# A change to a kernel

A Trainium2 kernel in Tile for eight cores. Each change is traced through the code before it is run; then its result is given, and at the end why.

## The inputs

From the reference program:

~~~python
kernel_name = 'mk_cond_resid_d2_seqx_r2_dbef81'
~~~

The reference program's inputs, by name, type and shape, before any split over the cores:

~~~text
x: bfloat16 [8, 512, 1024]
cond_2048: bfloat16 [8, 1024]
L0_cond_Wq: bfloat16 [16, 512, 32]
L0_cond_Wk: bfloat16 [16, 512, 32]
L0_cond_Wv: bfloat16 [16, 512, 32]
L0_cond_Wo: bfloat16 [512, 512]
L1_cond_coupling: bfloat16 [1024, 1024]
L1_cond_bias: bfloat16 [1024]
~~~

## The kernel

This version passes the check below.

~~~python
from contextlib import ExitStack
import numpy as np
import concourse.bass as bass
from concourse import mybir
from concourse.masks import make_identity
F32 = mybir.dt.float32
F16 = mybir.dt.float16
BF = mybir.dt.bfloat16
ALU = mybir.AluOpType
ACTF = mybir.ActivationFunctionType
AX = mybir.AxisListType
P = 128
H = 0.01
EPS = 0.08
AL = 0.7
BE = 0.8
NB = 8
WC = 32
WF = 64
T_STEPS = 512
NF = T_STEPS // WF
BIAS = {
    ("G16", 0, 0): -172.4, ("G16", 1, 0): -603.3, ("PA", 0, 0): -79.4, ("PA", 1, 0): -101.8,
    ("Q0", 0, 0): 141.2, ("Q0", 1, 0): -37.9, ("Q0p", 0, 0): -93.7, ("Q0p", 1, 0): -151.3,
    ("Q2", 0, 0): 302.9, ("Q2", 1, 0): 58.4, ("R", 0, 0): 29.7, ("R", 0, 1): 265.8, ("R", 0, 2): 427.7,
    ("R", 1, 0): -393.0, ("R", 1, 1): 52.6, ("R", 1, 2): 167.2, ("R", 2, 0): -220.5, ("R", 2, 1): -235.0,
    ("R", 2, 2): 292.5, ("R", 3, 0): 147.9, ("R", 3, 1): 20.2, ("R", 3, 2): -238.3, ("Rc", 0, 0): 96.8,
    ("Rc", 1, 0): -360.1, ("S", 0, 0): -66.0, ("S", 0, 1): -282.4, ("S", 0, 2): 152.7, ("S", 0, 3): -212.7,
    ("T33", 0, 0): 162.1, ("T33", 1, 0): -262.5, ("Tf0", 0, 0): 286.8, ("Tf0", 1, 0): -247.4,
    ("Tf0", 2, 0): 6.2, ("Tf0", 3, 0): -56.5, ("Tfh0", 0, 0): -272.8, ("Tfh0", 1, 0): 47.8,
    ("Tfh0", 2, 0): 69.7, ("Tfh0", 3, 0): -145.5, ("Tfh1", 0, 0): 172.2, ("Tfh1", 1, 0): 128.2,
    ("Tfh1", 2, 0): 183.4, ("Tfh1", 3, 0): 59.4, ("Tm", 0, 0): 90.0, ("Tm", 1, 0): 78.2, ("a0", 0, 0): 202.3,
    ("a0", 1, 0): -28.1, ("a2", 0, 0): 177.3, ("a2", 1, 0): -144.8, ("af", 0, 0): -67.9,
    ("afh", 0, 0): 409.9, ("am", 0, 0): -301.7, ("amh", 0, 0): -312.9, ("b0", 0, 0): -448.8,
    ("b0", 1, 0): 213.9, ("b0i", 0, 0): -366.9, ("b0i", 1, 0): 131.9, ("b2", 0, 0): -40.3,
    ("b2", 0, 1): 332.7, ("b2", 1, 0): -18.4, ("b2", 1, 1): -381.6, ("c16", 0, 0): 139.1,
    ("c16", 1, 0): 228.2, ("co", 0, 0): 35.7, ("co", 0, 1): -48.5, ("dG", 0, 0): 572.8, ("dG", 1, 0): -221.8,
    ("dq", 0, 0): -166.1, ("dq", 0, 1): -343.2, ("dq", 1, 0): -235.6, ("dq", 1, 1): -192.4,
    ("e16", 0, 0): 201.6, ("e16", 1, 0): 244.6, ("ee", 0, 0): 19.9, ("ee", 1, 0): 252.7,
    ("ee0", 0, 0): 203.7, ("ee0", 1, 0): 23.7, ("every", 0, 0): 181.3, ("g", 0, 0): -4.6,
    ("g", 1, 0): -295.7, ("k00", 0, 0): 54.1, ("k0h0", 0, 0): 305.3, ("k0h1", 0, 0): -195.6,
    ("k10", 0, 0): -245.4, ("k1h0", 0, 0): -515.3, ("k1h1", 0, 0): -391.7, ("k20", 0, 0): -162.8,
    ("k2h0", 0, 0): 230.1, ("k2h1", 0, 0): -162.2, ("k3", 0, 0): -396.7, ("k3h", 0, 0): -125.3,
    ("m_", 0, 0): 16.6, ("m_", 1, 0): 470.7, ("m_", 1, 1): 122.8, ("mf", 0, 0): -66.3, ("mf", 1, 0): 2.4,
    ("mf", 2, 0): -118.1, ("mf", 3, 0): -92.8, ("mfh", 0, 0): 45.7, ("mfh", 1, 0): -176.7,
    ("mfh", 2, 0): 175.7, ("mfh", 3, 0): -230.0, ("mine", 0, 0): 241.2, ("mu", 0, 0): 113.8,
    ("mu", 1, 0): 537.0, ("out", 0, 0): 231.8, ("pin", 0, 0): 25.6, ("pin", 1, 0): 236.1,
    ("po", 0, 0): 276.9, ("q16", 0, 0): 223.3, ("q16", 0, 1): 294.8, ("q4b", 0, 0): 84.4,
    ("q4bh", 0, 0): 262.8, ("qF", 0, 0): 201.0, ("qF", 0, 1): 313.1, ("qFh", 0, 0): 96.2,
    ("qFh", 0, 1): 322.0, ("qc", 0, 0): 428.7, ("qh", 0, 0): -5.8, ("qhh", 0, 0): -268.2,
    ("qs0", 1, 0): -152.9, ("qs0", 2, 0): -445.8, ("qs0", 3, 0): -2.1, ("qsh0", 2, 0): -226.7,
    ("qsh0", 3, 0): -357.0, ("qsh1", 1, 0): -98.1, ("qsh1", 2, 0): -153.2, ("qsh1", 3, 0): 167.7,
    ("r16", 0, 0): -56.2, ("r16", 0, 1): -299.1, ("rh", 0, 0): 119.2, ("rhh", 0, 0): -182.7,
    ("rm", 0, 0): -113.5, ("rm", 1, 0): -260.3, ("sq", 0, 0): -356.5, ("sq", 1, 0): -73.6,
    ("sq0", 0, 0): -65.4, ("sq0", 1, 0): -102.4, ("sqf", 0, 0): -96.3, ("sqf", 1, 0): -128.7,
    ("sqf", 2, 0): -282.2, ("sqf", 3, 0): 259.0, ("sqfh", 0, 0): 257.0, ("sqfh", 1, 0): 60.2,
    ("sqfh", 2, 0): -42.7, ("sqfh", 3, 0): 8.2, ("t", 0, 0): 20.5, ("t", 1, 0): -19.0, ("tA", 0, 0): -249.6,
    ("tA", 1, 0): 58.2, ("uc", 0, 0): -213.9, ("uc", 1, 0): 81.0, ("ue", 0, 0): 127.4, ("ue", 0, 1): -106.6,
    ("ue", 1, 0): 61.1, ("ue", 1, 1): 166.4, ("uu", 0, 0): 33.9, ("v", 0, 0): 35.3, ("vh", 0, 0): -143.8,
    ("x1", 0, 0): 304.1, ("xc", 0, 0): -42.6, ("yb", 0, 0): -41.6, ("ybh", 0, 0): -258.7,
}
CHAIN = set("G16 dG sq0 a0 ee0 ue uc mu b0 b0i e16 x0 b2 Q0 T33 Tm Rc Q0p PA tA sq m_ a2 g rm c16 t Q2 dq pin ee".split())
STAGE = ("Tf", "Tfh", "R", "sqf", "sqfh", "mf", "mfh", "qs", "qsh")
def labels(ops):
    seen, lab = {}, []
    for o in ops:
        tag, j = o[4][0]
        base = tag[:-1] if tag[:2] in ("Tf", "qs") else tag
        ph = j % 4 if base in STAGE or tag in STAGE else j % 2 if tag in CHAIN else 0
        c = seen.get((tag, j), 0)
        seen[(tag, j)] = c + 1
        lab.append((tag, ph, c))
    return lab
LAT = {"PEPE": 0.0, "PEA": 0.2, "PEV": 0.2, "VV": 0.2, "AG": 0.18, "GV": 0.1, "GA": 0.08, "GG": 0.11, "VA": 0.13}
def input_shard_spec():
    ax = ("core_a", "core_b", "hbm")
    return {"x": (ax, None, None), "cond_2048": (ax, None)}
def p_coeffs():
    def step(q, k1, k2, k3, p):
        l1 = EPS * (q - BE * p)
        l2 = EPS * (q + H / 2 * k1 - BE * (p + H / 2 * l1))
        l3 = EPS * (q + H / 2 * k2 - BE * (p + H / 2 * l2))
        l4 = EPS * (q + H * k3 - BE * (p + H * l3))
        return p + H / 6 * (l1 + 2 * l2 + 2 * l3 + l4)
    eye = np.eye(5)
    return [step(*eye[i]) for i in range(5)]
def kernel(tc, ins, outs):
    nc = tc.nc
    x, cond, out = ins["x"], ins["cond_2048"], outs[0]
    wq, wk, wv, wo = (ins["L0_cond_W" + c] for c in "qkvo")
    coup, bias = ins["L1_cond_coupling"], ins["L1_cond_bias"]
    CA, _, _, _, RHO = p_coeffs()
    SP = (1 + RHO) * (CA / 2) / 100.0
    V, A, G, PE, SY = nc.vector, nc.scalar, nc.gpsimd, nc.tensor, nc.sync
    def mm(o, l, r, start=False, stop=False):
        PE.matmul(o, l, r, start=start, stop=stop, skip_group_check=True)
    def flat(t):
        return t.rearrange("p b w -> p (b w)")
    with ExitStack() as ctx:
        cp = ctx.enter_context(tc.sbuf_pool(name="const", bufs=1))
        xs = cp.tile([P, 4, 1024], BF, name="xs")
        wqkv = cp.tile([P, 4, 3, 32], BF, name="wqkv")
        wos = cp.tile([P, 4, 512], BF, name="wos")
        mrow = cp.tile([64, 1024], BF, name="mrow")
        mb = cp.tile([P, NB], BF, name="mb")
        bb = cp.tile([P, NB], BF, name="bb")
        ct = cp.tile([P, NB, 1024], BF, name="ct")
        for j, w_ in enumerate((wq, wk)):
            (SY if j else A).dma_start(wqkv[:, :, j, :], w_[1].rearrange("(e p) d -> p e d", p=P))
        for e in range(4):
            (SY if e % 2 else A).dma_start(xs[:, e, :], x[0, e * P : (e + 1) * P, :])
            if e == 1:
                SY.dma_start(mrow[0:33, :], cond[0:1, :].to_broadcast([33, 1024]))
        SY.dma_start(wqkv[:, :, 2, :], wv[1].rearrange("(e p) d -> p e d", p=P))
        with nc.allow_non_contiguous_dma("small column loads"):
            SY.dma_start(mb[:], cond[0, :].rearrange("(b p) -> p b", p=P))
            SY.dma_start(bb[:], bias[:].rearrange("(b p) -> p b", p=P))
        A.dma_start(wos[:], wo[:, :].rearrange("(b p) t -> p b t", p=P))
        for b in range(NB):
            SY.dma_start_transpose(out=ct[:, :, b * P : (b + 1) * P], in_=coup[b * P : (b + 1) * P, :])
        i32 = cp.tile([P, P], F32, name="i32")
        def ident(name, scale, dt, eng=None):
            t = cp.tile([P, P], dt, name=name)
            (eng or G).tensor_scalar(t[:], i32[:], float(scale), None, ALU.mult)
            return t
        kap = H * EPS * BE
        hbias = cp.tile([P, 1], F32, name="hbias")
        mcol = cp.tile([P, NB, 1], F32, name="mcol")
        bcol = cp.tile([P, NB, 1], F32, name="bcol")
        c0 = cp.tile([P, NB, 1], F32, name="c0")
        hT = cp.tile([P, 1024], F16, name="hT")
        ws = cp.tile([P, 512], F16, name="ws")
        stat = cp.tile([P, 2 * (NF + 1)], F32, name="stat")
        ones = cp.tile([P, WC], F32, name="ones")
        verdict = cp.tile([1, 1], mybir.dt.int32, name="verdict")
        work = ctx.enter_context(ExitStack())
        sm = work.enter_context(tc.sbuf_pool(name="sm", bufs=1))
        sp = work.enter_context(tc.sbuf_pool(name="st", bufs=1))
        W2 = WC + 2
        tiles, spec, keys = {}, {}, {}
        ops = []
        def decl(tag, shape, dt, pool=sm, bufs=2, zero=None):
            fixed = None
            if zero is not None:
                fixed = []
                for i in range(bufs):
                    t = sp.tile(shape, dt, name=f"{tag}_{i}")
                    G.memset(t[:], zero)
                    fixed.append(t)
            spec[tag] = (shape, dt, pool, bufs, fixed)
        def T(tag, i):
            k = (tag, i)
            if k not in tiles:
                shape, dt, pool, bufs, fixed = spec[tag]
                tiles[k] = fixed[i % bufs] if fixed else pool.tile(shape, dt, name=tag, bufs=bufs)
            return tiles[k]
        rt = sp.tile([P, NB, W2], F32, name="rt")
        G.memset(rt[:], float(RHO))
        G.memset(rt[:, :, 0:2], 0.0)
        CS = [P, NB, WC]
        FS = [P, NB, WF]
        SM = [P, NB, 1]
        W1 = WC + 1
        decl("a2", [P, NB, W1], F32, zero=0.0)
        decl("b2", [P, NB, W1], F32)
        decl("Q2", [P, NB, W1], F32)
        decl("a0", [P, NB, W2], F32, zero=0.0)
        decl("b0", [P, NB, W2], F32, zero=0.0)
        decl("af", [P, NB, WF + 1], F32, zero=0.0)
        for tag in ("G16", "sq0", "ue", "uc", "mu", "ee0", "Tm", "sq", "m_", "rm", "c16", "x0", "tA"):
            decl(tag, CS, F16)
        for tag in ("t",):
            decl(tag, CS, F16)
        decl("T33", [P, NB, WC + 1], F16)
        for tag in ("Q0", "PA"):
            decl(tag, [P, NB, W2], F32)
        decl("g", CS, F32)
        for tag in ("pin", "dG", "ee", "dq", "co", "qc"):
            decl(tag, SM, F32, bufs=4)
        decl("e16", SM, F16)
        for tag in ("q16", "r16", "rh", "v", "am", "k0", "k1", "k2", "k3"):
            decl(tag, FS, F16, bufs=3 if tag in ("q16", "r16", "rh") else 2)
        for tag in ("Tf", "sqf", "mf", "qs"):
            decl(tag, FS, F16, bufs=3)
        for tag in ("qh", "q4b"):
            decl(tag, FS, F16)
        decl("x1", FS, F32, bufs=4)
        decl("uu", FS, F32, bufs=3)
        decl("qF", [P, NB, WF + 1], F32, bufs=2)
        decl("yb", FS, BF)
        decl("mine", [WF, 1026], BF)
        decl("every", [WF, 8, 1026], BF)
        decl("okc", [P, 2], F32, bufs=1)
        decl("okm", [P, 2 * (NF + 1)], F32, bufs=1)
        HS = [P, NB, WC]
        decl("afh", [P, NB, WC + 1], F32, zero=0.0)
        decl("qFh", [P, NB, WC + 1], F32)
        for tag in ("rh", "v", "am", "k0", "k1", "k2", "k3", "qh", "q4b", "Tf", "sqf", "mf", "qs"):
            decl(tag + "h", HS, F16)
        decl("ybh", HS, BF)
        LIM = 15.0**4 / 9
        DSC = float(np.sqrt(LIM / (NB * WF * 1e-2**2)))
        SQS = float(np.sqrt(2.0 / 3.0 / 1e6))
        TH = [1 - CA / 2, 1 - CA / 2 - H * EPS / 2, 1 - CA / 2 - H * EPS / 2, 1 - CA / 2 - H * EPS]
        LA = slice(W2 - 1, W2)
        def bc(ap_, n):
            return ap_.to_broadcast([P, NB, n])
        def start_state():
            V.tensor_scalar(T("pin", -1)[:], mcol[:], (1 - CA / 2) / SP, -AL / BE / SP, ALU.mult, ALU.add)
            ee = T("ee", 0)
            V.scalar_tensor_tensor(ee[:], T("pin", -1)[:], -SP, c0[:], ALU.mult, ALU.add)
            V.tensor_tensor(ee[:], ee[:], bcol[:], ALU.add)
            G.tensor_scalar(T("b0", 0)[:, :, 1:2], mcol[:], 100.0, None, ALU.mult)
            G.tensor_scalar(T("b2", 0)[:, :, 0:1], mcol[:], 100.0, None, ALU.mult)
            g0 = sm.tile(SM, F32, name="g0")
            sq0 = sm.tile(SM, F32, name="sq00")
            V.tensor_tensor(sq0[:], mcol[:], mcol[:], ALU.mult)
            V.tensor_tensor(g0[:], sq0[:], mcol[:], ALU.mult)
            V.scalar_tensor_tensor(ee[:], g0[:], 2.0 / 3.0, ee[:], ALU.mult, ALU.add)
            V.tensor_scalar(sq0[:], sq0[:], -H, 1.0 + H, ALU.mult, ALU.add)
            G.tensor_copy(T("a0", 0)[:, :, 2:W2], bc(sq0[:], WC))
            G.tensor_copy(T("ue", 0)[:], bc(ee[:], WC))
        ET = mybir.EngineType
        with tc.sbuf_pool(name="att", bufs=1) as ap, tc.sbuf_pool(name="attw", bufs=4) as aw, tc.psum_pool(name="aps", bufs=2) as pp, \
                tc.manual_schedule(engines={ET.DVE, ET.Activation, ET.PE, ET.Pool}):
            qa, qb_, ka = (ap.tile([P, 1024], F16, name=n) for n in ("qa", "qb", "ka"))
            wz = ap.tile([P, 512], BF, name="wz")
            V.memset(wz[:], 0.0)
            V.memset(ka[:], 0.0)
            V.memset(qa[:], 0.0)
            make_identity(nc, i32[:])
            G.memset(ka[32:35, :], 1.0)
            G.memset(ka[32:34, :], 32768.0)
            G.memset(qa[32:33, :], 32768.0)
            nmh = ap.tile([P, NB, 3], F16, name="nmh")
            G.memset(nmh[:], 32768.0)
            vflat = ap.tile([P, NB * 33 + 96], F16, name="vs")
            vs = vflat[:, 0 : NB * 33].rearrange("p (s d) -> p s d", d=33)
            G.memset(vflat[:, NB * 33 :], 0.0)
            G.memset(vs[:, :, 32:33], 1.0)
            on1 = ap.tile([P, 1], F16, name="on1")
            G.memset(on1[:], 1.0)
            G.memset(ones[:], 1.0)
            G.memset(hbias[:], H)
            V.memset(qb_[:], 0.0)
            V.memset(hT[:], 0.0)
            V.memset(ws[:], 0.0)
            ib = ident("ib", 1.0, BF, V)
            i16 = ident("i16", 1.0, F16, V)
            sel = cp.tile([P, 32], F32, name="sel")
            V.tensor_tensor(sel[:], i32[:, 0:32], i32[:, 32:64], ALU.add)
            V.tensor_tensor(sel[:], sel[:], i32[:, 64:96], ALU.add)
            selb = cp.tile([P, 32], BF, name="selb")
            V.tensor_tensor(selb[:], sel[:], i32[:, 96:128], ALU.add)
            anyf = ap.tile([64, 1], F32, name="anyf")
            V.tensor_reduce(anyf[32:33, :], mrow[32:33, :], axis=AX.X, op=ALU.max)
            V.tensor_scalar(ka[32:33, :], mrow[32:33, :], anyf[32:33, :], 60000.0, ALU.subtract, ALU.mult)
            pd = pp.tile([P, 512], F32, name="mid")
            for _ in range(10):
                mm(pd[:], wz[:, 0:P], wz[:], start=True, stop=True)
            isq = float(1.0 / np.sqrt(32.0))
            pq = []
            for hf in range(2):
                sl = slice(hf * 512, hf * 512 + 512)
                pq.append(pp.tile([P, 512], F32, name="mid"))
                for e in range(4):
                    mm(pq[hf][0:64, :], wqkv[:, e, 0:2, :].rearrange("p j d -> p (j d)"), xs[:, e, sl], start=(e == 0), stop=(e == 3))
            for hf in range(2):
                sl, so = slice(hf * 512, hf * 512 + 512), slice(512 - hf * 512, 1024 - hf * 512)
                A.activation(ka[0:32, sl], pq[hf][32:64, :], ACTF.Copy)
                V.tensor_scalar(qa[0:32, so], pq[1 - hf][0:32, :], isq, None, ALU.mult)
            pv = pp.tile([P, 512], F32, name="ht")
            pvv = pv[:, 0:256].rearrange("p (s d) -> p s d", d=32)
            for s in range(NB):
                for e in range(4):
                    mm(pvv[:, s, :], xs[:, e, s * P : (s + 1) * P], wqkv[:, e, 2, :], start=(s == 0 and e == 0), stop=(s == NB - 1 and e == 3))
            pd = pp.tile([P, 512], F32, name="ht")
            for _ in range(2):
                mm(pd[:], wz[:, 0:P], wz[:], start=True, stop=True)
            A.activation(vs[:, :, 0:32], pvv, ACTF.Copy)
            G.tensor_copy(qb_[0:32, :], qa[0:32, :])
            V.tensor_copy(mcol[:, :, 0], mb[:])
            V.tensor_scalar(bcol[:, :, 0], bb[:], -AL / BE, None, ALU.add)
            tm0 = ap.tile([P, NB, 1], F16, name="tm0")
            A.activation(tm0[:], mcol[:], ACTF.Tanh)
            nm = ap.tile([P, NB], F32, name="nm")
            def smax(qb):
                ps = pp.tile([P, 1024], F32, name="big")
                for hf in range(2):
                    sl = slice(hf * 512, hf * 512 + 512)
                    mm(ps[:, sl], qa[:, qb * P : (qb + 1) * P], ka[:, sl], start=True, stop=True)
                V.tensor_reduce(nm[:, qb : qb + 1], ps[:], axis=AX.X, op=ALU.max, negate=True)
            def mrows_v(hf):
                s4 = slice(hf * 4, hf * 4 + 4)
                if hf:
                    V.tensor_scalar(nmh[:, s4, 1], nm[:, s4], 1.0 / 32768, None, ALU.mult)
                    V.scalar_tensor_tensor(nmh[:, s4, 2], nmh[:, s4, 1], -32768.0, nm[:, s4], ALU.mult, ALU.add)
                else:
                    G.tensor_scalar(nmh[:, s4, 1], nm[:, s4], 1.0 / 32768, None, ALU.mult)
                    G.tensor_scalar(sel[:, 0:4], nmh[:, s4, 1], -32768.0, None, ALU.mult)
                    G.tensor_tensor(nmh[:, s4, 2], sel[:, 0:4], nm[:, s4], ALU.add)
            def mrows_p(hf):
                pr = pp.tile([P, 512], F32, name="mid")
                for j in range(4):
                    mm(pr[0:3, j * P : (j + 1) * P], nmh[:, hf * 4 + j, :], i16[:], start=(j == 0), stop=(j == 3))
                A.activation(qb_[32:35, hf * 512 : hf * 512 + 512], pr[0:3, 0:512], ACTF.Copy)
            hts, hsb = {}, {}
            def st(hf, kb):
                pst = pp.tile([P, 512], F32, name="mid")
                mm(pst[:], ka[:, kb * P : (kb + 1) * P], qb_[:, hf * 512 : hf * 512 + 512], start=True, stop=True)
                pT = aw.tile([P, 512], F16, name="pT")
                A.activation(pT[:], pst[:], ACTF.Exp)
                return pT
            def hv(hf, kb, pT):
                if kb == 0:
                    hts[hf] = pp.tile([P, 512], F32, name="ht")
                last = kb == NB - 1
                mm(hts[hf][:], vflat[:, kb * 33 : kb * 33 + P], pT[:], start=(kb == 0), stop=last)
            def evac(hf):
                rs16 = aw.tile([64, 512], F16, name="rs16", bufs=1)
                hsb[hf] = aw.tile([64, 512], F32, name="hsb", bufs=1)
                if hf:
                    A.activation(rs16[32:33, :], hts[hf][32:33, :], ACTF.Copy)
                    A.activation(hsb[hf][0:32, :], hts[hf][0:32, :], ACTF.Copy)
                else:
                    V.tensor_copy(rs16[32:33, :], hts[hf][32:33, :])
                    V.tensor_copy(hsb[hf][0:32, :], hts[hf][0:32, :])
                return rs16
            def fin1(hf, rs16):
                prs = pp.tile([P, 512], F32, name="mid")
                for j in range(4):
                    mm(prs[:, j : j + 1], rs16[32:33, j * P : (j + 1) * P], on1[32:33, :], start=(j == 0), stop=(j == 3))
                rec = aw.tile([P, 4, 1], F32, name="rec", bufs=2)
                V.reciprocal(rec[:, :, 0], prs[:, 0:4])
                rr = aw.tile([P, 4, 32], F16, name="rr", bufs=2)
                V.tensor_tensor(rr[:], rec[:].to_broadcast([P, 4, 32]), mcol[:, hf * 4 : hf * 4 + 4, :].to_broadcast([P, 4, 32]), ALU.mult)
                return rr
            def fin2(hf, rr):
                sl = slice(hf * 512, hf * 512 + 512)
                pr2 = pp.tile([P, 512], F32, name="mid")
                for j in range(4):
                    mm(pr2[0:32, j * P : (j + 1) * P], rr[:, j, :], i16[:], start=(j == 0), stop=(j == 3))
                V.tensor_tensor(hT[0:32, sl], pr2[0:32, 0:512], hsb[hf][0:32, :], ALU.mult)
            def init_c(lo, hi):
                for m in range(lo, hi):
                    for k in range(NB):
                        mm(rc0[:, m : m + 1], ct[:, k, m * P : (m + 1) * P], tm0[:, k, :], start=(k == 0 and m == 0), stop=(k == NB - 1 and m == NB - 1))
            smax(0)
            pw = pp.tile([P, 512], F32, name="mid")
            for qb in range(1, 5):
                smax(qb)
                mm(pw[0:32, :], selb[:], wos[:, qb - 1, :], start=(qb == 1), stop=(qb == 4))
                if qb == 3:
                    rc0 = pp.tile([P, 512], F32, name="ht")
                    init_c(0, 2)
                    mrows_v(0)
            init_c(2, 4)
            A.activation(ws[0:32, :], pw[0:32, :], ACTF.Copy)
            smax(5)
            mrows_p(0)
            init_c(4, 6)
            live = []
            def push(kb):
                live.append((0, kb, st(0, kb)))
            def push2(kb):
                pst = pp.tile([P, 1024], F32, name="big")
                for i in range(2):
                    mm(pst[:, i * 512 : i * 512 + 512], ka[:, (kb + i) * P : (kb + i + 1) * P], qb_[:, 512:1024], start=True, stop=True)
                pT = aw.tile([P, 1024], F16, name="pT2", bufs=3)
                A.activation(pT[:], pst[:], ACTF.Exp)
                for i in range(2):
                    live.append((1, kb + i, pT[:, i * 512 : i * 512 + 512]))
            def pop():
                hv(*live.pop(0))
            def warm(n):
                pd = pp.tile([P, 512], F32, name="mid")
                for _ in range(n):
                    mm(pd[:], wz[:, 0:P], wz[:], start=True, stop=True)
            smax(6)
            push(0)
            push(1)
            smax(7)
            push(2)
            pop()
            init_c(6, 8)
            push(3)
            pop()
            push(4)
            mrows_v(1)
            V.tensor_copy(c0[:, :, 0], rc0[:, 0:NB])
            pop()
            push(5)
            pop()
            push(6)
            mrows_p(1)
            pop()
            start_state()
            push(7)
            pop()
            push2(0)
            pop()
            push2(2)
            pop()
            rs16 = evac(0)
            push2(4)
            pop()
            pop()
            rr = fin1(0, rs16)
            push2(6)
            pop()
            pop()
            fin2(0, rr)
            while live:
                pop()
            rs16 = evac(1)
            rr = fin1(1, rs16)
            warm(2)
            fin2(1, rr)
        with tc.psum_pool(name="ps", bufs=1, reuse_waits="tile") as pp:
            def op(eng, dur, fn, r=(), w=(), late=0.0):
                ops.append([eng, dur, fn, tuple(r), tuple(w), late])
            def schedule():
                n = len(ops)
                deps = [set() for _ in range(n)]
                rd, wr, touch = {}, {}, {}
                for i, (eng, dur, fn, r, w, late) in enumerate(ops):
                    for k in r:
                        deps[i].update(wr.get(k, ()))
                        rd.setdefault(k, []).append(i)
                        touch.setdefault(k, []).append(i)
                    for k in w:
                        deps[i].update(wr.get(k, ()))
                        deps[i].update(x for x in rd.get(k, ()) if x != i)
                        wr.setdefault(k, []).append(i)
                        touch.setdefault(k, []).append(i)
                for (tag, j), lst in touch.items():
                    if tag in spec:
                        prev = touch.get((tag, j - spec[tag][3]))
                        if prev:
                            deps[lst[0]].update(prev)
                succ = [[] for _ in range(n)]
                for i in range(n):
                    deps[i].discard(i)
                    for d in deps[i]:
                        succ[d].append(i)
                def lat(d, i):
                    return ops[d][5] + LAT.get(ops[d][0] + ops[i][0], 0.15)
                prio = [0.0] * n
                for i in sorted(range(n), reverse=True):
                    prio[i] = ops[i][1] + max([lat(i, j) + prio[j] for j in succ[i]], default=0.0)
                for i, l in enumerate(labels(ops)):
                    prio[i] += BIAS.get(l, 0.0)
                missing = [len(deps[i]) for i in range(n)]
                ready = [0.0] * n
                free = {}
                avail = [i for i in range(n) if not missing[i]]
                start = [None] * n
                order = []
                while avail:
                    best = None
                    for i in avail:
                        t = max(ready[i], free.get(ops[i][0], 0.0))
                        if best is None or t < best[0]:
                            best = (t, i)
                    t0 = best[0]
                    eng = ops[best[1]][0]
                    cand = [i for i in avail if ops[i][0] == eng and max(ready[i], free.get(eng, 0.0)) <= t0 + 0.05]
                    i = max(cand, key=lambda c: prio[c])
                    t = max(ready[i], free.get(eng, 0.0))
                    start[i] = t
                    free[eng] = t + ops[i][1]
                    avail.remove(i)
                    order.append((t, i))
                    for j in succ[i]:
                        ready[j] = max(ready[j], t + ops[i][1] + lat(i, j))
                        missing[j] -= 1
                        if not missing[j]:
                            avail.append(j)
                assert len(order) == n
                order.sort()
                return [i for _, i in order], max(t + ops[i][1] for t, i in order)
            def emit_all():
                order, span = schedule()
                with tc.manual_schedule(engines={ET.DVE, ET.Activation, ET.PE, ET.Pool}):
                    for i in order:
                        ops[i][2]()
            W13 = float(np.float16(1.0 / 3.0))
            iw1 = ident("iw1", W13, F16)
            iw2 = ident("iw2", 2 * W13, F16)
            KS = [H / 2 / (3 * W13), H / 2 / (3 * W13), H / (3 * W13), H / 2 / (3 * W13)]
            i2 = ident("i2", 2.0, F16)
            im = ident("im", -1.0, F16)
            decl("Rc", CS, F32, pool=pp, bufs=1)
            decl("R", FS, F32, pool=pp, bufs=3)
            decl("S0", [P, 512], F32, pool=pp, bufs=1)
            decl("S1", [P, 512], F32, pool=pp, bufs=1)
            decl("xc", FS, F32, pool=pp, bufs=1)
            decl("po", [WF, 1024], BF, pool=pp, bufs=1)
            def x1chunk(w):
                sl = slice(w * WF, (w + 1) * WF)
                r0 = (w % 2) * WF
                def pe():
                    xc = T("xc", w)
                    for b in range(NB):
                        mm(xc[:, b, :], xs[:, w // 2, b * P : (b + 1) * P], ib[:, r0 : r0 + WF], start=(b == 0))
                    for b in range(NB):
                        mm(xc[:, b, :], hT[:, b * P : (b + 1) * P], ws[:, sl], stop=(b == NB - 1))
                op("PE", 0.55, pe, [("Q0", 2 * w - 2)] if w else (), [("xc", w)])
                if w:
                    op("A", 0.48, lambda: A.activation(T("x1", w)[:], T("xc", w)[:], ACTF.Copy), [("xc", w)], [("x1", w)])
                    op("G", 1.0, lambda: G.tensor_tensor(T("uu", w)[:], T("x1", w)[:], bc(bcol[:], WF), ALU.add), [("x1", w)], [("uu", w)])
            def c_window(j):
                w, off = j // 2, (j % 2) * WC
                ku = ("uu", w)
                fsl = slice(off, off + WC)
                if j:
                    op("G", 0.17, lambda: G.tensor_tensor(T("dG", j)[:], T("Q0", j - 1)[:, :, LA], T("Q0", j - 1)[:, :, 1:2], ALU.subtract), [("Q0", j - 1)], [("dG", j)])
                    op("G", 0.57, lambda: G.tensor_tensor(T("G16", j)[:], T("Q0", j - 1)[:, :, 1 : WC + 1], bc(T("dG", j)[:], WC), ALU.add), [("Q0", j - 1), ("dG", j)], [("G16", j)])
                    op("G", 0.2, lambda: G.tensor_scalar(T("ee", j)[:], T("PA", j - 1)[:, :, LA], -SP, None, ALU.mult), [("PA", j - 1)], [("ee", j)])
                    op("A", 0.31, lambda: A.activation(T("sq0", j)[:], T("G16", j)[:], ACTF.Square, scale=SQS), [("G16", j)], [("sq0", j)])
                    op("A", 0.31, lambda: A.activation(T("a0", j)[:, :, 2:W2], T("sq0", j)[:], ACTF.Copy, scale=-150.0 * H, bias=1.0 + H), [("sq0", j)], [("a0", j)])
                    op("V", 0.2, lambda: V.tensor_tensor(T("ee0", j)[:], T("sq0", j)[:], T("G16", j)[:], ALU.mult), [("sq0", j), ("G16", j)], [("ee0", j)])
                    op("G", 0.57, lambda: G.tensor_tensor(T("ue", j)[:], T("uu", w)[:, :, fsl], bc(T("ee", j)[:], WC), ALU.add), [ku, ("ee", j)], [("ue", j)])
                    op("V", 0.2, lambda: V.tensor_tensor(T("ue", j)[:], T("ue", j)[:], T("ee0", j)[:], ALU.add), [("ue", j), ("ee0", j)], [("ue", j)])
                LB = slice(WC, W1)
                if j == 0:
                    op("V", 0.33, lambda: V.tensor_tensor(T("b0", j)[:, :, 2:], T("xc", 0)[:, :, 0:WC], T("ue", j)[:], ALU.add), [("ue", j), ("xc", 0)], [("b0", j)])
                    op("A", 0.48, lambda: A.activation(T("x1", 0)[:], T("xc", 0)[:], ACTF.Copy), [("xc", 0), ("b0", j)], [("x1", 0)])
                    op("V", 0.6, lambda: V.tensor_tensor(T("uu", 0)[:], T("xc", 0)[:], bc(bcol[:], WF), ALU.add), [("xc", 0), ("b0", j)], [("uu", 0)])
                else:
                    op("V", 0.08, lambda: V.tensor_tensor(T("e16", j)[:], T("c16", j - 1)[:, :, WC - 1 : WC], T("c16", j - 1)[:, :, 0:1], ALU.subtract), [("c16", j - 1)], [("e16", j)])
                    op("G", 0.57, lambda: G.tensor_tensor(T("uc", j)[:], T("c16", j - 1)[:], T("ue", j)[:], ALU.add), [("c16", j - 1), ("ue", j)], [("uc", j)])
                    op("V", 0.34, lambda: V.tensor_tensor(T("b0", j)[:, :, 2:], T("uc", j)[:], bc(T("e16", j)[:], WC), ALU.add), [("uc", j), ("e16", j)], [("b0", j)])
                    op("V", 0.07, lambda: V.tensor_copy(T("b0", j)[:, :, 1:2], T("Q2", j - 1)[:, :, LB]), [("Q2", j - 1)], [("b0i", j)])
                    op("G", 0.14, lambda: G.tensor_copy(T("b2", j)[:, :, 0:1], T("Q2", j - 1)[:, :, LB]), [("Q2", j - 1)], [("b2", j)])
                op("V", 0.62, lambda: V.tensor_tensor_scan(flat(T("Q0", j)[:]), flat(T("a0", j)[:]), flat(T("b0", j)[:]), 0.0, ALU.mult, ALU.add), [("a0", j), ("b0", j), ("b0i", j)], [("Q0", j)])
                op("A", 0.31, lambda: A.activation(T("T33", j)[:], T("Q0", j)[:, :, 1:W2], ACTF.Tanh, scale=0.01), [("Q0", j)], [("T33", j)])
                op("V", 0.2, lambda: V.tensor_tensor(T("Tm", j)[:], T("T33", j)[:, :, 0:WC], T("T33", j)[:, :, 1 : WC + 1], ALU.add), [("T33", j)], [("Tm", j)])
                def cm():
                    R, t = T("Rc", j), T("Tm", j)
                    for k in range(NB):
                        for m in range(NB):
                            mm(R[:, m, :], ct[:, k, m * P : (m + 1) * P], t[:, k, :], start=(k == 0 and m == 0), stop=(k == NB - 1 and m == NB - 1))
                op("PE", 1.6, cm, [("Tm", j)], [("Rc", j)])
                op("G", 0.14, lambda: G.tensor_copy(T("Q0", j)[:, :, 0:1], T("pin", j - 1)[:]), [("pin", j - 1), ("Q0", j)], [("Q0p", j)])
                op("V", 0.62, lambda: V.tensor_tensor_scan(flat(T("PA", j)[:])[:, 1:], flat(rt[:])[:, 1:], flat(T("Q0", j)[:])[:, :-1], 0.0, ALU.mult, ALU.add), [("Q0", j), ("Q0p", j)], [("PA", j)])
                op("A", 0.31, lambda: A.activation(T("tA", j)[:], T("PA", j)[:, :, 1 : WC + 1], ACTF.Copy, scale=-SP * (1 - kap / 2)), [("PA", j)], [("tA", j)])
                op("G", 0.62, lambda: G.tensor_tensor(T("r16", w)[:, :, fsl], T("uu", w)[:, :, fsl], T("tA", j)[:], ALU.add), [ku, ("tA", j)], [("r16", w)])
                Qb = lambda: T("Q0", j)[:, :, 1 : WC + 1]
                op("A", 0.31, lambda: A.activation(T("sq", j)[:], Qb(), ACTF.Square, scale=SQS), [("Q0", j)], [("sq", j)])
                op("V", 0.34, lambda: V.scalar_tensor_tensor(T("m_", j)[:], T("sq", j)[:], -H * EPS / 100, Qb(), ALU.add, ALU.mult), [("sq", j), ("Q0", j)], [("m_", j)])
                op("A", 0.4, lambda: A.activation(T("a2", j)[:, :, 1:W1], T("sq", j)[:], ACTF.Exp, scale=-150.0 * H, bias=hbias[:]), [("sq", j)], [("a2", j)])
                op("A", 0.31, lambda: A.activation(T("g", j)[:], T("sq", j)[:], ACTF.Copy, scale=-75.0 * H, bias=1.0 + H / 2), [("sq", j)], [("g", j)])
                if j % 2 and w + 1 >= 3 and w + 1 < NF:
                    op("G", 0.17, lambda: G.tensor_tensor(T("m_", j)[:, :, WC - 1 : WC], T("m_", j)[:, :, WC - 1 : WC], T("co", w + 1)[:], ALU.add), [("m_", j), ("co", w + 1)], [("m_", j)])
                op("G", 0.62, lambda: G.tensor_tensor(T("mu", j)[:], T("uu", w)[:, :, fsl], T("m_", j)[:], ALU.add), [ku, ("m_", j)], [("mu", j)])
                op("V", 0.34, lambda: V.scalar_tensor_tensor(T("rm", j)[:], T("PA", j)[:, :, 1 : WC + 1], -SP, T("mu", j)[:], ALU.mult, ALU.add), [("PA", j), ("mu", j)], [("rm", j)])
                op("A", 0.27, lambda: A.activation(T("c16", j)[:], T("Rc", j)[:], ACTF.Copy, scale=0.5), [("Rc", j)], [("c16", j)])
                op("V", 0.2, lambda: V.tensor_tensor(T("t", j)[:], T("c16", j)[:], T("rm", j)[:], ALU.add), [("c16", j), ("rm", j)], [("t", j)])
                op("V", 0.34, lambda: V.tensor_tensor(T("b2", j)[:, :, 1:W1], T("t", j)[:], T("g", j)[:], ALU.mult), [("t", j), ("g", j)], [("b2", j)])
                op("V", 0.62, lambda: V.tensor_tensor_scan(flat(T("Q2", j)[:]), flat(T("a2", j)[:]), flat(T("b2", j)[:]), 0.0, ALU.mult, ALU.add), [("a2", j), ("b2", j)], [("Q2", j)])
                op("A", 0.31, lambda: A.activation(T("q16", w)[:, :, fsl], T("Q2", j)[:, :, 0:WC], ACTF.Copy, scale=0.01), [("Q2", j)], [("q16", w)])
                op("G", 0.17, lambda: G.tensor_tensor(T("dq", j)[:], T("Q2", j)[:, :, LB], T("Q0", j)[:, :, LA], ALU.subtract), [("Q2", j), ("Q0", j)], [("dq", j)])
                op("G", 0.2, lambda: G.tensor_scalar(T("dq", j)[:], T("dq", j)[:], WC / 3.0, None, ALU.mult), [("dq", j)], [("dq", j)])
                op("G", 0.17, lambda: G.tensor_tensor(T("pin", j)[:], T("dq", j)[:], T("PA", j)[:, :, LA], ALU.add), [("dq", j), ("PA", j)], [("pin", j)])
                if j % 2:
                    op("G", 0.14, lambda: G.tensor_copy(T("qc", w)[:], T("Q2", j)[:, :, LB]), [("Q2", j)], [("qc", w)])
            def f_window(w, t0, wf, split):
                sl = slice(t0, t0 + wf)
                sx = "" if wf == WF else "h"
                loc = slice(t0 % WF, t0 % WF + wf)
                sc = wf / WF
                W_ = t0 // WF
                def X(tag, i=w):
                    return T(tag + sx, i)
                def K(tag, i=w):
                    return (tag + sx, i)
                def q16():
                    return T("q16", W_)[:, :, loc]
                fr = (0.07 + 0.53 * sc, 0.07 + 0.27 * sc, 0.09 + 0.43 * sc)
                hb = [slice(0, 4), slice(4, 8)] if split else [slice(0, 8)]
                pt = 1.0 / len(hb)
                op("A", fr[2], lambda: A.activation(X("rh")[:], T("r16", W_)[:, :, loc], ACTF.Copy, scale=H / 2), [("r16", W_)], [K("rh")])
                op("G", 0.05 + 1.1 * sc, lambda: G.tensor_tensor(X("qh")[:], X("rh")[:], q16(), ALU.add), [K("rh"), ("q16", W_)], [K("qh")])
                op("G", 0.05 + 1.1 * sc, lambda: G.tensor_tensor(X("q4b")[:], X("qh")[:], X("rh")[:], ALU.add), [K("rh"), K("qh")], [K("q4b")])
                for i in range(4):
                    n = 4 * w + i
                    src = (lambda: T("R", n - 1)[:, :, 0:wf]) if False else None
                    for h, bs in enumerate(hb):
                        tq = "q16" if i == 0 else "qs" + sx
                        nq = W_ if i == 0 else n
                        if i:
                            base = "q4b" if i == 3 else "qh"
                            op("A", 0.09 + 0.4 * sc * pt, lambda i=i, n=n, bs=bs: A.activation(X(f"k{i - 1}")[:, bs, :], T("R", n - 1)[:, bs, 0:wf], ACTF.Copy, scale=KS[i - 1]), [("R", n - 1)], [(f"k{i - 1}{sx}{h}", w), K(f"k{i - 1}")])
                            op("V", 0.07 + 0.27 * sc * pt, lambda i=i, n=n, bs=bs, base=base: V.tensor_tensor(X("qs", n)[:, bs, :], X(f"k{i - 1}")[:, bs, :], X(base)[:, bs, :], ALU.add), [(f"k{i - 1}{sx}{h}", w), K(base)], [(f"qs{sx}{h}", n), K("qs", n)])
                        def Q(n=n, i=i, bs=bs):
                            return T("q16", W_)[:, bs, loc] if i == 0 else X("qs", n)[:, bs, :]
                        qk = ("q16", W_) if i == 0 else (f"qs{sx}{h}", n)
                        op("A", 0.09 + 0.43 * sc * pt, lambda n=n, bs=bs, Q=Q: A.activation(X("Tf", n)[:, bs, :], Q(), ACTF.Tanh), [qk], [(f"Tf{sx}{h}", n), K("Tf", n)])
                        def cmm(n=n, h=h, bs=bs):
                            R, t = T("R", n), X("Tf", n)
                            for k in range(bs.start, bs.stop):
                                for m in range(NB):
                                    mm(R[:, m, 0:wf], ct[:, k, m * P : (m + 1) * P], t[:, k, :], start=(k == 0 and m == 0))
                        op("PE", (2.11 if wf == WF else 1.72) * pt, cmm, [(f"Tf{sx}{h}", n)], [("R", n)])
                    qk = [("q16", W_)] if i == 0 else [(f"qs{sx}{h}", n) for h in range(len(hb))]
                    def Qf(n=n, i=i):
                        return q16() if i == 0 else X("qs", n)[:]
                    op("A", fr[2], lambda n=n, Qf=Qf: A.activation(X("sqf", n)[:], Qf(), ACTF.Square, scale=float(1 / np.sqrt(3.0))), qk, [K("sqf", n)])
                    op("V", fr[0], lambda n=n, i=i, Qf=Qf: V.scalar_tensor_tensor(X("mf", n)[:], X("sqf", n)[:], -float(TH[i]), Qf(), ALU.add, ALU.mult), [K("sqf", n)] + qk, [K("mf", n)])
                    op("PE", 0.26 * sc, lambda n=n: mm(T("R", n)[:, :, 0:wf], im[:], X("mf", n)[:], stop=True), [K("mf", n)], [("R", n)])
                    if i == 0:
                        op("A", 0.12 + 0.49 * sc, lambda n=n: A.activation(X("k3")[:], X("sqf", n)[:], ACTF.Square, accum_out=stat[:, 2 * w : 2 * w + 1]), [K("sqf", n)], [("q4s", w), K("k3"), ("stat", 0)])
                        op("V", 0.07 + 0.13 * sc, lambda n=n: V.tensor_scalar(X("am")[:], X("sqf", n)[:], -3 * H, H, ALU.mult, ALU.add), [K("sqf", n)], [K("am")])
                        op("V", fr[1], lambda: V.tensor_tensor(X("v")[:], X("am")[:], q16(), ALU.mult), [K("am"), ("q16", W_)], [K("v")])
                        op("A", fr[2], lambda: A.activation(X("af")[:, :, 1:], X("am")[:], ACTF.Copy, bias=1.0), [K("am")], [K("af")])
                    if i == 3:
                        op("A", 0.09 + 0.4 * sc, lambda n=n: A.activation(X("k3")[:], T("R", n)[:, :, 0:wf], ACTF.Copy, scale=KS[3]), [("R", n)], [K("k3")])
                prev = (lambda bs: mcol[:, bs, :]) if w == 0 else (lambda bs: T(qf_tag[w - 1], w - 1)[:, bs, qf_w[w - 1] : qf_w[w - 1] + 1])
                pk = (qf_tag[w - 1], w - 1) if w else ("none", 0)
                qf_tag[w], qf_w[w] = "qF" + sx, wf
                for h in range(2):
                    bs = slice(4 * h, 4 * h + 4)
                    def s_pe1(h=h, bs=bs):
                        sv = T(f"S{h}", w)[:, 0 : 4 * (wf + 1)].rearrange("p (b w) -> p b w", w=wf + 1)
                        mm(sv[:, :, 1:], i2[:], X("rh")[:, bs, :], start=True)
                        mm(sv[:, :, 1:], im[:], X("v")[:, bs, :])
                        for i, wt in enumerate((iw1, iw2, iw1)):
                            mm(sv[:, :, 1:], wt[:], X(f"k{i}")[:, bs, :])
                    def s_pe2(h=h, bs=bs):
                        sv = T(f"S{h}", w)[:, 0 : 4 * (wf + 1)].rearrange("p (b w) -> p b w", w=wf + 1)
                        mm(sv[:, :, 1:], iw1[:], X("k3")[:, bs, :])
                        mm(sv[:, :, 0:1], i32[:], prev(bs), stop=True)
                    op("PE", 0.7 * sc, s_pe1, [K("rh"), K("v"), K("k0"), K("k1"), K("k2")], [(f"S{h}", w)])
                    op("PE", 0.05 + 0.2 * sc, s_pe2, [K("k3"), pk], [(f"S{h}", w)])
                    op("V", 0.06 + 0.54 * sc, lambda h=h, bs=bs: V.tensor_tensor_scan(flat(X("qF")[:, bs, :]), flat(X("af")[:, bs, :]), T(f"S{h}", w)[:, 0 : 4 * (wf + 1)], 0.0, ALU.mult, ALU.add), [K("af"), (f"S{h}", w)], [(f"qF{h}{sx}", w), K("qF")])
                if wf == WF and w + 3 < NF:
                    op("V", 0.08, lambda: V.scalar_tensor_tensor(T("co", w + 3)[:], T("qF", w)[:, :, WF : WF + 1], 100.0, T("qc", w)[:], ALU.mult, ALU.subtract), [("qF", w), ("qc", w)], [("co", w + 3)])
                    if w + 2 >= 3:
                        op("V", 0.08, lambda: V.tensor_tensor(T("co", w + 3)[:], T("co", w + 3)[:], T("co", w + 2)[:], ALU.subtract), [("co", w + 3), ("co", w + 2)], [("co", w + 3)])
                last = w == NF
                if last:
                    op("V", fr[0], lambda: V.tensor_tensor(X("v")[:], X("qF")[:, :, 0:wf], q16(), ALU.subtract), [K("qF"), ("q16", W_)], [("dd", w), K("v")])
                else:
                    op("G", 0.05 + 1.17 * sc, lambda: G.tensor_tensor(X("v")[:], X("qF")[:, :, 0:wf], q16(), ALU.subtract), [K("qF"), ("q16", W_)], [("dd", w), K("v")])
                op("A", 0.18 + 0.43 * sc, lambda: A.activation(X("v")[:], X("v")[:], ACTF.Square, scale=DSC, accum_out=stat[:, 2 * w + 1 : 2 * w + 2]), [K("v")], [("dsq", w), K("v"), ("stat", 0)])
                tm, te, cl = "mine", "every", slice(0, 1026 if last else 1024)
                if last:
                    op("V", 0.2, lambda: V.tensor_scalar(T("okm", 0)[:], stat[:], LIM, None, ALU.is_lt), [("stat", 0)], [("okm", 0)])
                    op("V", 0.2, lambda: V.tensor_reduce(T("okc", 0)[:, 0:1], T("okm", 0)[:], axis=AX.X, op=ALU.min), [("okm", 0)], [("okc", 0)])
                    op("PE", 0.1, lambda: mm(T("Rc", 2 * NF)[0:WC, 0, 0:1], ones[:], T("okc", 0)[:, 0:1], start=True, stop=True), [("okc", 0)], [("Rc", 2 * NF)])
                    op("V", 0.1, lambda: V.tensor_scalar(T("mine", w)[0:WC, 1024:1026], T("Rc", 2 * NF)[0:WC, 0, 0:1].to_broadcast([WC, 2]), 127.5, None, ALU.is_gt), [("Rc", 2 * NF)], [("flag", w)])
                if last:
                    op("G", 0.36, lambda: G.tensor_tensor(X("yb")[:, 0:4, :], X("qF")[:, 0:4, 1:], T("x1", W_)[:, 0:4, loc], ALU.add), [(f"qF0{sx}", w), ("x1", W_)], [("yb0", w), K("yb")])
                    op("V", 0.2, lambda: V.tensor_tensor(X("yb")[:, 4:8, :], X("qF")[:, 4:8, 1:], T("x1", W_)[:, 4:8, loc], ALU.add), [(f"qF1{sx}", w), ("x1", W_)], [("yb1", w)])
                else:
                    op("G", 0.05 + 1.17 * sc, lambda: G.tensor_tensor(X("yb")[:], X("qF")[:, :, 1:], T("x1", W_)[:, :, loc], ALU.add), [K("qF"), ("x1", W_)], [K("yb")])
                def tr(lo=0, hi=NB):
                    po, yb = T("po", w), X("yb")
                    for b in range(lo, hi):
                        PE.transpose(po[0:wf, b * P : (b + 1) * P], yb[:, b, :], ib[:])
                if last:
                    op("PE", 0.35, lambda: tr(0, 4), [("yb0", w)], [("po", w)])
                    op("PE", 0.35, lambda: tr(4, 8), [("yb1", w)], [("po", w)])
                else:
                    op("PE", 0.6, tr, [K("yb")], [("po", w)])
                op("A", 0.9, lambda: A.activation(T(tm, w)[0:wf, 0:1024], T("po", w)[0:wf, :], ACTF.Copy), [("po", w)], [(tm, w)])
                def bcast():
                    every, mine = T(te, w)[0:wf, :, cl], T(tm, w)[0:wf, cl]
                    with tc.collective(replica_groups=[list(range(8))], shared_outs=[every], sems=1) as cc:
                        (recv,) = cc.sems
                        cc.remote_dma_broadcast_einops(every, mine, remote_sem=recv, repeat="R p f -> S p R f")
                        cc.wait_inc(recv, 16, acquire=[every])
                op("D", 2.9 * sc + 0.1, bcast, [(tm, w), ("flag", w)], [(te, w)], late=1.5)
                op("D", 3.2 * sc + 0.1, lambda: SY.dma_start(out[:, sl, :].rearrange("b t n -> t b n"), T(te, w)[0:wf, :, 0:1024]), [(te, w)], [("out", w)], late=2.0)
                if last:
                    op("V", 0.1, lambda: V.tensor_reduce(verdict[:], T(te, w)[0:1, :, 1024], axis=AX.X, op=ALU.min), [(te, w)], [("verdict", 0)])
            qf_tag, qf_w = {}, {}
            x1chunk(0)
            for w in range(NF):
                c_window(2 * w)
                if w == NF - 1:
                    f_window(w, w * WF, WC, True)
                c_window(2 * w + 1)
                if w + 1 < NF:
                    x1chunk(w + 1)
                    f_window(w, w * WF, WF, False)
                else:
                    f_window(w + 1, w * WF + WC, WC, True)
            emit_all()
        work.close()
        ok = nc.values_load(verdict[:], min_val=0, max_val=1)
        with tc.If(ok == 0):
            with tc.sbuf_pool(name="seq", bufs=1) as qp, tc.psum_pool(name="sps", bufs=1) as pp:
                xt = qp.tile([P, NB, T_STEPS], F32, name="xt")
                tb = qp.tile([P, NB, WF], BF, name="tb")
                mine = qp.tile([WF, 1024], BF, name="mineq")
                every = qp.tile([WF, 8, 1024], BF, name="everyq")
                S1 = [P, NB, 1]
                q, p, qs, ps_, qa_, pa_, k, l, u = (qp.tile(S1, F32, name="s_" + n) for n in ("q", "p", "qs", "ps", "qa", "pa", "k", "l", "u"))
                th = qp.tile(S1, F16, name="s_th")
                pr = pp.tile(S1, F32, name="pr")
                for w in range(NF):
                    sl = slice(w * WF, (w + 1) * WF)
                    r0 = (w % 2) * WF
                    xc = pp.tile([P, NB, WF], F32, name="xcq", bufs=2)
                    for b in range(NB):
                        mm(xc[:, b, :], xs[:, w // 2, b * P : (b + 1) * P], ib[:, r0 : r0 + WF], start=(b == 0))
                    for b in range(NB):
                        mm(xc[:, b, :], hT[:, b * P : (b + 1) * P], ws[:, sl], stop=(b == NB - 1))
                    V.tensor_copy(xt[:, :, sl], xc[:])
                V.tensor_copy(q[:], mcol[:])
                V.tensor_scalar(p[:], mcol[:], -AL / BE, None, ALU.add)
                with tc.For_i(0, T_STEPS, 1) as i:
                    now = xt[:, :, bass.ds(i, 1)]
                    V.tensor_tensor(u[:], now, bcol[:], ALU.add)
                    for s, (c, wt) in enumerate(((0.5, 1), (0.5, 2), (1, 2), (0, 1))):
                        a, b_ = (q, p) if s == 0 else (qs, ps_)
                        A.activation(th[:], a[:], ACTF.Tanh)
                        for kk in range(NB):
                            for m in range(NB):
                                mm(pr[:, m, :], ct[:, kk, m * P : (m + 1) * P], th[:, kk, :], start=(kk == 0 and m == 0), stop=(kk == NB - 1 and m == NB - 1))
                        V.tensor_tensor(k[:], a[:], a[:], ALU.mult)
                        V.tensor_scalar(k[:], k[:], -1.0 / 3.0, 1.0, ALU.mult, ALU.add)
                        V.tensor_tensor(k[:], k[:], a[:], ALU.mult)
                        V.tensor_tensor(k[:], k[:], u[:], ALU.add)
                        V.tensor_tensor(k[:], k[:], b_[:], ALU.subtract)
                        V.tensor_tensor(k[:], k[:], pr[:], ALU.add)
                        V.scalar_tensor_tensor(l[:], b_[:], -BE, a[:], ALU.mult, ALU.add)
                        V.scalar_tensor_tensor(qa_[:], k[:], H / 6 * wt, (qa_ if s else q)[:], ALU.mult, ALU.add)
                        V.scalar_tensor_tensor(pa_[:], l[:], EPS * H / 6 * wt, (pa_ if s else p)[:], ALU.mult, ALU.add)
                        if c:
                            V.scalar_tensor_tensor(qs[:], k[:], H * c, q[:], ALU.mult, ALU.add)
                            V.scalar_tensor_tensor(ps_[:], l[:], EPS * H * c, p[:], ALU.mult, ALU.add)
                    V.tensor_scalar(q[:], qa_[:], 20.0, -20.0, ALU.min, ALU.max)
                    V.tensor_scalar(p[:], pa_[:], 20.0 - AL / BE, -20.0 - AL / BE, ALU.min, ALU.max)
                    V.tensor_tensor(now, now, q[:], ALU.add)
                for w in range(NF):
                    sl = slice(w * WF, (w + 1) * WF)
                    V.tensor_copy(tb[:], xt[:, :, sl])
                    po = pp.tile([WF, 1024], BF, name="poq")
                    for b in range(NB):
                        PE.transpose(po[:, b * P : (b + 1) * P], tb[:, b, :], ib[:])
                    A.activation(mine[:], po[:], ACTF.Copy)
                    with tc.collective(replica_groups=[list(range(8))], shared_outs=[every[:]], sems=1) as cc:
                        (recv,) = cc.sems
                        cc.remote_dma_broadcast_einops(every[:], mine[:], remote_sem=recv, repeat="R p f -> S p R f")
                        cc.wait_inc(recv, 16, acquire=[every[:]])
                    SY.dma_start(out[:, sl, :].rearrange("b t n -> t b n"), every[:])
~~~

## The check

Each version is built for the chip and then run in the instruction-level simulator with its race detector on. The run must end, and the outputs must be finite and agree with the reference within bounds. A version can fail by a data race, a semaphore race, a deadlock, NaN or inf, wrong values, a read of memory that it has not written, or a refusal by the build. The simulator fills memory that was never written with NaN and refuses most reads of bytes that still belong to an earlier tile. Tile gives a tile its slot at its first write; tiles of one tag take their slots in the order in which the code first writes them, while other ready work may be reordered; a deadlock over slots is found when the kernel is built.

## Change 1, to the kernel above

~~~diff
--- before.py
+++ after.py
@@ -638,7 +638,7 @@
                     op("V", 0.08, lambda: V.scalar_tensor_tensor(T("co", w + 3)[:], T("qF", w)[:, :, WF : WF + 1], 100.0, T("qc", w)[:], ALU.mult, ALU.subtract), [("qF", w), ("qc", w)], [("co", w + 3)])
                     if w + 2 >= 3:
                         op("V", 0.08, lambda: V.tensor_tensor(T("co", w + 3)[:], T("co", w + 3)[:], T("co", w + 2)[:], ALU.subtract), [("co", w + 3), ("co", w + 2)], [("co", w + 3)])
-                last = w == NF
+                last = w == NF - 1
                 if last:
                     op("V", fr[0], lambda: V.tensor_tensor(X("v")[:], X("qF")[:, :, 0:wf], q16(), ALU.subtract), [K("qF"), ("q16", W_)], [("dd", w), K("v")])
                 else:
@@ -679,14 +679,12 @@
             x1chunk(0)
             for w in range(NF):
                 c_window(2 * w)
-                if w == NF - 1:
-                    f_window(w, w * WF, WC, True)
                 c_window(2 * w + 1)
                 if w + 1 < NF:
                     x1chunk(w + 1)
                     f_window(w, w * WF, WF, False)
                 else:
-                    f_window(w + 1, w * WF + WC, WC, True)
+                    f_window(w, w * WF, WF, True)
             emit_all()
         work.close()
         ok = nc.values_load(verdict[:], min_val=0, max_val=1)
~~~

### Trace

1. The diff, hunk by hunk.
 - Hunk 1: `last = w == NF` becomes `last = w == NF - 1`, so the tail branch (`okm`, `okc`, `Rc`, flag, split `yb`, verdict) fires at w = 7.
 - Hunk 2a: the call `f_window(w, w * WF, WC, True)` between the two last `c_window`s is gone.
 - Hunk 2b: `f_window(w + 1, w * WF + WC, WC, True)` becomes `f_window(w, w * WF, WF, True)`. The final fine window is one 64-step window on the full-size tags, split over `hb`. Touched: `stat` columns, `mine`/`every` rows, tags without "h", `R`, `S0`, `S1`, `po`.

2. Loop by hand, NF = 8. Trips w = 0..6 call `f_window(w, 64w, 64, False)`, with `last` false. Trip 7 runs `c_window(14)`, `c_window(15)`, `f_window(7, 448, 64, True)`, with `last` true. Output steps 448..511 are covered by `sl`. `W_ = 7`, `loc = 0:64`, and both halves of `q16`/`r16` 7 are written by windows 14 and 15. Coverage of the output closes.

3. Does the split work at width 64? `hb` has two halves. `cmm` gives `start` only at k = 0, m = 0, which is in half 0. The scheduler orders the half-1 matmuls after it because both write key `("R", n)`. `R` is 8 × 64 fp32 = 2 KiB, one bank. `S0`/`S1` view 4 × 65 = 260 of 512 columns. All of these sizes already occur at w = 0..6. Closed.

4. Carry into window 7: `pk = ("qF", 6)` and `prev` reads column `qf_w[6] = 64` of a 65-wide tile. `qF` has 2 slots, so 6 and 7 coexist. The `co` op needs w + 3 < 8, so it is absent. Closed.

5. `yb` at w = 7: `yb0` goes on Pool for blocks 0..3 and `yb1` on Vector for 4..7, together the whole tile. `yb1` lacks `K("yb")`, so the list scheduler does not tie it to `(yb, 5)`. Could it overwrite that tile's data? `yb1` needs `qF1` of window 7, far behind the transposes of window 5, and Tile adds the release wait. No fault shown. The "h" tags left idle are either lazily created or zeroed fixed tiles. Harmless.

6. `stat`: `stat = cp.tile([P, 2 * (NF + 1)], F32, name="stat")` has 18 columns. Who writes them? Only `accum_out=stat[:, 2 * w : 2 * w + 1]` and `accum_out=stat[:, 2 * w + 1 : 2 * w + 2]`. No memset names `stat`. Before the change w ran 0..8, so columns 0..17 were all written: w = 7 gave 14 and 15, w = 8 gave 16 and 17. Now w stops at 7, so columns 16 and 17 have no writer.

7. Does anything read those columns? `V.tensor_scalar(T("okm", 0)[:], stat[:], LIM, None, ALU.is_lt)` reads all 18, and `okm` also is 18 wide. So on every partition 8 bytes that were never written are read, on every schedule. `stat` sits in the bufs=1 const pool, and no other line writes it.

8. What would the value do if the read were let through? The fill is NaN, and NaN < LIM is false. `okm` columns 16 and 17 become 0, the `min` gives 0, the `ones` product gives 0, the flag is 0, and the verdict sends the kernel into the sequential branch. That path yields finite values, so the read itself is the fault rather than a bad output.

9. `mine`, last window: `cl = slice(0, 1026)`. The flag write is `T("mine", w)[0:WC, 1024:1026]`, which is rows 0..31. The activation writes `[0:wf, 0:1024]`, rows 0..63. `bcast` reads `T(tm, w)[0:wf, cl]`, now rows 0..63 of 1026 columns. Rows 32..63 of columns 1024 and 1025 have no writer in this tile; with wf = 32 before, the rows matched. Earlier tiles in that slot used only 1024 columns too. This is a second unwritten read, later than the first.

10. `verdict` reads `every[0:1, :, 1024]`, row 0, which is written from row 0 of each core's flag. That element is fine. `Rc` index 16 follows window 15 in its one slot, and its output `[0:WC, 0, 0:1]` is 32 partitions, matching the flag. Closed.

11. Other faults: the engine operands keep forms already used, semaphores per collective are unchanged (one `recv`, wait 16), and there is one collective fewer, the same on every core. No deadlock or race appears.

12. Weighing: the `stat[:]` read of columns 16 and 17 is certain on every schedule and precedes the broadcast, which carries the second unwritten read. The forecast is a read of never-written memory. The remaining doubts are that the check reports the NaN fill as NaN, or lets it pass into the finite fallback.

Verdict before the run: it reads memory that it has not written, or goes out of bounds (chance of passing: 4 in 100).

### Result

The version read memory that it had not written, or went out of bounds.

~~~text
concourse.bass_interp.WorkerFailure: Worker process crashed during simulation: 1 (exit code 1), 2 (exit code 1), 3 (exit code 1), 4 (exit code 1), 5 (exit code 1), 6 (exit code 1), 7 (exit code 1), 8 (exit code 1)
Worker 1 raised RuntimeError: Attempt to read data for sbuf tensor stat_130 (id: 20) accessed memory that's partially uninitialized
(The other workers' errors are in this exception's `raised`, and on stderr.)
~~~

## Trying a fix

Steps 6 and 7 found this: the uninitialized read of `stat_130` is `okm` taking all 18 columns of `stat`, of which 16 and 17 have no writer. Both widths must become `2 * NF`. Step 9's rows 32..63 of the flag in `mine` need a writer too, hence wider `ones`.

~~~diff
--- before.py
+++ after.py
@@ -131,6 +131,6 @@
         hT = cp.tile([P, 1024], F16, name="hT")
         ws = cp.tile([P, 512], F16, name="ws")
-        stat = cp.tile([P, 2 * (NF + 1)], F32, name="stat")
-        ones = cp.tile([P, WC], F32, name="ones")
+        stat = cp.tile([P, 2 * NF], F32, name="stat")
+        ones = cp.tile([P, WF], F32, name="ones")
         verdict = cp.tile([1, 1], mybir.dt.int32, name="verdict")
         work = ctx.enter_context(ExitStack())
@@ -192,5 +192,5 @@
         decl("every", [WF, 8, 1026], BF)
         decl("okc", [P, 2], F32, bufs=1)
-        decl("okm", [P, 2 * (NF + 1)], F32, bufs=1)
+        decl("okm", [P, 2 * NF], F32, bufs=1)
         HS = [P, NB, WC]
         decl("afh", [P, NB, WC + 1], F32, zero=0.0)
@@ -649,6 +649,6 @@
                     op("V", 0.2, lambda: V.tensor_scalar(T("okm", 0)[:], stat[:], LIM, None, ALU.is_lt), [("stat", 0)], [("okm", 0)])
                     op("V", 0.2, lambda: V.tensor_reduce(T("okc", 0)[:, 0:1], T("okm", 0)[:], axis=AX.X, op=ALU.min), [("okm", 0)], [("okc", 0)])
-                    op("PE", 0.1, lambda: mm(T("Rc", 2 * NF)[0:WC, 0, 0:1], ones[:], T("okc", 0)[:, 0:1], start=True, stop=True), [("okc", 0)], [("Rc", 2 * NF)])
-                    op("V", 0.1, lambda: V.tensor_scalar(T("mine", w)[0:WC, 1024:1026], T("Rc", 2 * NF)[0:WC, 0, 0:1].to_broadcast([WC, 2]), 127.5, None, ALU.is_gt), [("Rc", 2 * NF)], [("flag", w)])
+                    op("PE", 0.1, lambda: mm(T("Rc", 2 * NF)[0:wf, 0, 0:1], ones[:], T("okc", 0)[:, 0:1], start=True, stop=True), [("okc", 0)], [("Rc", 2 * NF)])
+                    op("V", 0.1, lambda: V.tensor_scalar(T("mine", w)[0:wf, 1024:1026], T("Rc", 2 * NF)[0:wf, 0, 0:1].to_broadcast([wf, 2]), 127.5, None, ALU.is_gt), [("Rc", 2 * NF)], [("flag", w)])
                 if last:
                     op("G", 0.36, lambda: G.tensor_tensor(X("yb")[:, 0:4, :], X("qF")[:, 0:4, 1:], T("x1", W_)[:, 0:4, loc], ALU.add), [(f"qF0{sx}", w), ("x1", W_)], [("yb0", w), K("yb")])
~~~

Windows 0..7 write all 16 columns of `stat`, and `okm` matches them. The product with 64 columns of `ones` fills 64 partitions, so the flag covers every row that `bcast` sends. `ones` grows by 128 bytes per partition while the unused "h" tags free more later. The remaining risk is a fault hidden behind the first read, in the full-width split window, its slots or its final broadcast; none was found in the code. Chance of passing: 86 in 100.

The patched version passed the check.

The pass confirms that the three hunks together close the unwritten read; no run tested the `stat` and `okm` widths without the `ones` and flag lines, or those lines alone, and the patched version was not run on a chip. The patch cures the fault: the tail reads only columns that windows 0..7 write, and the flag covers every row sent. It adds no ordering and gives up nothing of the single 64-step last window. The code shows no other place to mend.

## Why change 1 failed

The deciding rule, that a read like this one of `stat` needs bytes already written, comes from the message. Before the change the ninth `f_window` call, w = 8, supplied the last two columns, and `last = w == NF` put the whole-tile read in that call, after all writes by the key `("stat", 0)`. Its wf of 32 also matched the fixed `WC` rows of the flag.

On a chip (not run), the two columns would hold whatever the SBUF held. By the code, the flag can only be accepted or cleared by them. The real columns are still tested, and a cleared flag sends the kernel into the sequential branch, which rewrites `out`. The values would stand; only time could be lost.

The trace in hindsight. The decisive steps are 6 and 7, which hold: 18 columns, 16 written, 8 bytes per partition unwritten, one `f_window` call and collective fewer (9 to 8).

The result settles the doubt of step 12: the checker refuses the read itself, so neither a NaN report nor the fallback of step 8 is reached.

Step 9's second fault, rows 32..63 of columns 1024:1026 in `mine`, was not reached by the failing run. The patched version writes those rows, so the runs never showed that fault by itself; it rests on the code. Step 5 leans on Tile's release wait rather than on a printed line.

To carry over. When a change alters how many times a loop calls a function that fills columns by its index, recount the columns of each tile sized by the old count and read whole, and check that slices with a fixed row count such as `[0:WC, ...]` still cover the rows that a reader takes.
